# A change to a kernel

A Trainium2 kernel in raw Bass. Each change is traced through the code before it is run; then its result is given, and at the end why.

## The inputs

The reference program's inputs, by name, type and shape:

~~~text
x: float32 [1250, 768]
src: int32 [20000]
dst: int32 [20000]
edge_type_3: int32 [20000]
L0_gnn_W_fc: float32 [64, 64]
L0_gnn_attn_l: float32 [12, 64]
L0_gnn_attn_r: float32 [12, 64]
L0_gnn_W_res: float32 [64, 64]
L0_ffn_router_w: float32 [8, 768]
L0_ffn_w1: float32 [8, 768, 384]
L0_ffn_b1: float32 [8, 384]
L0_ffn_w2: float32 [8, 384, 768]
L0_ffn_b2: float32 [8, 768]
L1_gnn_W1: float32 [3, 768, 768]
L1_gnn_q1: float32 [768, 4]
L1_gnn_k1: float32 [768, 4]
L1_gnn_b1: float32 [768]
L1_gnn_W2: float32 [3, 768, 768]
L1_gnn_q2: float32 [768, 1]
L1_gnn_k2: float32 [768, 1]
L1_gnn_b2: float32 [768]
L1_ffn_g1: float32 [768]
L1_ffn_b1: float32 [768]
L1_ffn_g2: float32 [768]
L1_ffn_b2: float32 [768]
L1_ffn_Wr: float32 [768]
L1_ffn_br: float32 []
L1_ffn_Wq: float32 [768, 768]
L1_ffn_bq: float32 [768]
L1_ffn_Wk: float32 [768, 768]
L1_ffn_bk: float32 [768]
L1_ffn_Wv: float32 [768, 768]
L1_ffn_bv: float32 [768]
L1_ffn_Wo: float32 [768, 768]
L1_ffn_bo: float32 [768]
L1_ffn_Wm: float32 [768, 768]
L1_ffn_bm: float32 [768]
L1_ffn_W1: float32 [768, 384]
L1_ffn_bf1: float32 [384]
L1_ffn_W2: float32 [384, 768]
L1_ffn_bf2: float32 [768]
~~~

## The kernel

This version passes the check below. Parts that the changes do not touch are left out, as marked.

~~~python
from contextlib import ExitStack
import numpy as np
import concourse.bass as bass
from concourse import mybir
F32 = mybir.dt.float32
BF16 = mybir.dt.bfloat16
U16 = mybir.dt.uint16
I32 = mybir.dt.int32
FR = mybir.dt.float32r
ALU = mybir.AluOpType
ACT = mybir.ActivationFunctionType
AX_X = mybir.AxisListType.X
N = 1250
D = 768
E = 20000
R = 3
TP = 125
NT = N // TP
P = 128
ET = E // TP
# ... lines 21 to 24 left out
SEMAPHORES = 138
SOFTWARE_SEMAPHORES = 11
# ... lines 27 to 31 left out
class Scope:
    ROOM = 40
    def __init__(self, g, ctx):
        self.g, self.nc, self.ctx = g, g.nc, ctx
        if not g.semaphores_live and g.semaphores_used > len(g.semaphore_ids) - self.ROOM:
            g.nc.all_engine_barrier(sems_to_clear=g.semaphore_ids)
            g.semaphores_used = 0
    def sb(self, name, shape, dt=F32, side="left"):
        return self.ctx.enter_context(self.nc.sbuf_tensor(name, shape, dt, side=side))
    def ps(self, name, shape):
        return self.ctx.enter_context(self.nc.psum_tensor(name, shape, F32))
    def sem(self, name):
        handle = self.nc.alloc_semaphore(name, self.g.semaphore_ids[self.g.semaphores_used])
        self.g.semaphores_used += 1
        self.g.semaphores_live += 1
        self.ctx.callback(self.give_back, handle)
        return handle
# ... lines 49 to 53 left out
    def sems(self, name, n):
        return [self.sem(f"{name}{i}") for i in range(n)]
# ... lines 56 to 58 left out
    return bass.AP(tensor=ap.tensor, offset=offset, ap=[[0, partitions], [1, width]])
def chain(engine, sem):
    count = [0]
    def link(instruction):
        count[0] += 1
        instruction.then_inc(sem, 1)
        engine.wait_ge(sem, count[0])
# ... lines 66 to 79 left out
    def __init__(self, s):
        self.far = [s.sb(f"far{b}", [TP, N], BF16, side="right") for b in range(2)]
        self.counts = [s.sb(f"counts{i}", [TP, NT, 3 * TP], U16, side="right") for i in range(2)]
        self.far_out, self.counts_out = s.sems("far_out", 2), s.sems("counts_out", 2)
# ... lines 84 to 88 left out
def count_edges(g, x, src, dst, etype, stores):
    with ExitStack() as ctx:
        s = Scope(g, ctx)
        sb, sem = s.sb, s.sem
# ... lines 93 to 115 left out
        masks = [sb(f"masks{i}", [TP, R, N], BF16) for i in range(2)]
        sums = [s.ps(f"sums{b}", [TP, 3, 512]) for b in range(2)]
        turned = [s.ps(f"turned{b}", [TP, 512]) for b in range(2)]
# ... lines 119 to 141 left out
        def bound(engine, k, item):
            low, high = ((0, ET - 1), (4, ET + 3), (4, ET))[item]
# ... lines 144 to 360 left out
        last = pe.transpose(out[c // 3][:, (c % 3) * TP:(c % 3 + 1) * TP], rows[:, t, c * 128:(c + 1) * 128],
                            g.ident[0:TP, 0:TP])
    last.then_inc(tiled, 1)
def normalize(g, tag, src, dst, dstT, gamma=None, beta=None, eps=1e-5, beside=None, stats=None, ahead=None, stored=None):
    with ExitStack() as ctx:
# ... lines 366 to 375 left out
        rows_done, turned, copied = s.sem(f"{tag}_rows"), s.sem(f"{tag}_turned"), s.sem(f"{tag}_copied")
# ... lines 377 to 455 left out
def normalize_twice(g, x, z, n, nT, gamma, beta, keep_in, keys, eps=1e-5):
    with ExitStack() as ctx:
# ... lines 458 to 465 left out
        offset = s.sb("zn_offset", [TP, NT])
# ... lines 467 to 469 left out
        rows_done, turned, copied = s.sem("zn_rows"), s.sem("zn_turned"), s.sem("zn_copied")
# ... lines 471 to 531 left out
        last = dve.bn_stats(g.row_stats[:, t, i, :], rows[:, t, i * 384:(i + 1) * 384])
    return last
def project_gat(g, hT, w_fc, w_res, attn_l, attn_r, ft, res, ks, qd):
    H, DH = 12, 64
    with ExitStack() as ctx:
# ... lines 537 to 577 left out
        def _(pool):
            pool.memset(pair[:, :, :], 0.0).then_inc(zeroed, 1)
            pool.memset(score_w[:, :, :, :], 0.0).then_inc(zeroed, 1)
            pool.memset(ft[:, :, :, DH:DH + 1], 1.0).then_inc(zeroed, 1)
        @block.vector
        def _(dve):
# ... lines 584 to 592 left out
            for k in range(2):
                for lr in range(2):
                    first = lr * H + k
# ... lines 596 to 598 left out
            for i in range(MORE):
# ... lines 600 to 603 left out
                dve.tensor_tensor(g.far_u[:, n, :], g.far_u[:, n, :], mask[:, 2, :], op=ALU.min).then_inc(merged, 1)
            for t in range(NT):
# ... lines 606 to 613 left out
                dve.tensor_copy(qd[:, t, :], score_ps[t % 2][0:TP, H:2 * H]).then_inc(rest_out, 1)
# ... lines 615 to 617 left out
        def _(pe):
            pe.wait_ge(w_in, 96)
            for i in range(2):
                pe.transpose(out_ps[0][:, i, 0:DH], w2[:, i, :], g.ident[0:DH, 0:DH])
            pe.transpose(out_ps[0][0:DH, 2, 0:2 * H], attn[:, :], g.ident[0:2 * H, 0:2 * H]).then_inc(w_turned, 1)
# ... lines 623 to 638 left out
        def _(act):
            for t in range(NT):
                act.wait_ge(made, t + 1)
                act.activation(res[:, t, :].rearrange("p (c e) -> p c e", c=KC), chunks[t % 2][:, :, 1, :], ACT.Copy)
                act.activation(ft[:, t, :, 0:DH].rearrange("p (c k) e -> p c k e", k=2),
                               chunks[t % 2][:, :, 0, :].rearrange("p c (k e) -> p c k e", k=2),
# ... lines 645 to 651 stand in the diff
    RB = len(row)
    MB = 4
    with ExitStack() as ctx:
        s = Scope(g, ctx)
        least_all = s.sb(f"{tag}_least", [P, CH])
        least = least_all[0:TP, :]
        most = s.sb(f"{tag}_most", [TP, NT, CH])
        leaky = s.sb(f"{tag}_leaky", [TP, NT, CH])
        top = s.sb(f"{tag}_top", [TP, NT, heads])
        scoresT = s.sb(f"{tag}_rowsT", [2 * CH if score_of else CH, N])
        rowsT = scoresT[0:CH, :]
        low = s.sb(f"{tag}_low", [CH, 1])
        junk = junk or [s.sb(f"{tag}_junk{i}", [TP, N])[:, :] for i in range(2)]
        mask = [s.sb(f"{tag}_mask{i}", [P, N], BF16) for i in range(MB)] if mask_of else None
        turn_ps = s.ps(f"{tag}_turn", [2 * CH if score_of else CH, 3, 512])
        score_ps = s.ps(f"{tag}_score_ps", [TP, 512]) if score_of else None
        tile, weights = score_of or (None, None)
        in_parts = bool(score_of) and len(tile(0, 0, 1)) == 2
        STEP = TP + 1 if in_parts else TP
        weight_parts = [s.sb(f"{tag}_score_w{j}", [128, KC, 2 * CH], FR) for j in range(2)] if in_parts else None
        scored, scores_out, weights_split = s.sem(f"{tag}_scored"), s.sem(f"{tag}_scores_out"), s.sem(f"{tag}_w_split")
        turned, copied, low_done = s.sem(f"{tag}_turned"), s.sem(f"{tag}_copied"), s.sem(f"{tag}_low_done")
        out_done, low_out, least_in = s.sem(f"{tag}_rows_out"), s.sem(f"{tag}_low_out"), s.sem(f"{tag}_least_in")
        row_in, mask_in = s.sems(f"{tag}_row_in", RB), s.sems(f"{tag}_mask_in", MB)
        junked, v_chain, low_scaled = s.sem(f"{tag}_junked"), s.sem(f"{tag}_vc"), s.sem(f"{tag}_low_scaled")
# ... lines 677 to 686 left out
        def keep_shifted(act):
            act.wait_ge(out_done, 16)
            act.wait_ge(low_done, 1)
# ... lines 690 to 698 left out
        def _(pe):
            if score_of:
                if in_parts:
                    pe.wait_ge(weights_split, 2)
                for j, (t0, t1) in enumerate(groups):
                    out = turn_ps[:, j, 0:(t1 - t0) * STEP]
                    for c in range(KC):
                        if in_parts:
                            last = three(pe, out, [x[:, c, :] for x in weight_parts], tile(c, t0, t1),
                                         c == 0, c == KC - 1)
                        else:
                            last = pe.matmul(out, weights[:, c, :, :, :].rearrange("p i r h -> p (i r h)"),
                                             tile(c, t0, t1)[0], start=(c == 0), stop=(c == KC - 1))
                last.then_inc(turned, 1)
                pe.wait_ge(copied, 3)
                for t in range(NT):
                    last = pe.transpose(score_ps[:, t * 2 * CH:(t + 1) * 2 * CH], scoresT[:, t * TP:(t + 1) * TP],
                                        g.ident[0:2 * CH, 0:2 * CH])
                last.then_inc(scored, 1)
            else:
                for t in range(NT):
                    last = pe.transpose(turn_ps[:, t // 4, (t % 4) * TP:(t % 4 + 1) * TP], ks[:, t, :],
                                        g.ident[0:TP, 0:TP])
# ... lines 722 to 727 stand in the diff
                other.pool(pool)
        @block.scalar
        def _(act):
            if other:
                other.load(act)
            act.wait_ge(turned, 1)
            for j, (t0, t1) in enumerate(groups):
                act.activation(scoresT[:, t0 * TP:t1 * TP].rearrange("p (a b) -> p a b", b=TP),
                               turn_ps[:, j, 0:(t1 - t0) * STEP].rearrange("p (a b) -> p a b", b=STEP)[:, :, 0:TP],
                               ACT.Copy).then_inc(copied, 1)
            if score_of:
                act.wait_ge(scores_out, 1)
            act.activation(ks_low[:, :, :], ks[:, :, :], ACT.Copy, scale=0.2).then_inc(low_scaled, 1)
# ... lines 741 to 746 stand in the diff
                if m >= MB:
                    sp.wait_ge(junked, (m - MB + 1) * group)
                sp.dma_start(mask[m % MB][:, :], mask_of(m // NT, m % NT)).then_inc(mask_in[m % MB], 16)
            def load_rows(n):
                if n >= RB:
                    sp.wait_ge(junked, (n - RB + 1) * NT * group)
                src = bass.AP(tensor=g.rows_dram.tensor, offset=n * group * N, ap=[[0, P], [N, group], [1, N]])
                sp.dma_start(row[n % RB], src).then_inc(row_in[n % RB], 16)
# ... lines 755 to 757 left out
            if early:
                early.load(sp)
            sp.wait_ge(copied, 3)
            sp.dma_start(g.rows_dram[0:CH, :], rowsT).then_inc(out_done, 16)
            sp.wait_ge(out_done, 16)
            for n in range(RB - 1):
                load_rows(n)
            sp.wait_ge(low_done, 1)
            sp.dma_start(g.low_dram[0:CH, :], low[:, :]).then_inc(low_out, 16)
            sp.wait_ge(low_out, 16)
            sp.dma_start(least_all[:, :], rows_of(g.low_dram, P, 0, CH)).then_inc(least_in, 16)
            for n in range(NG):
                for t in range(NT if mask else 0):
                    if n * NT + t + MB < NG * NT:
                        load_masks(n * NT + t + MB)
                    if t == 0 and n + RB - 1 < NG:
# ... lines 774 to 779 stand in the diff
                sp.wait_ge(shift_out, 16)
        @block.vector
        def _(dve):
            link = chain(dve, v_chain)
            if in_parts:
                flat = weights[:, :, :, :, :].rearrange("p c i r h -> p c (i r h)")
                dve.tensor_copy(weight_parts[0][:, :, :], flat).then_inc(weights_split, 1)
                dve.wait_ge(weights_split, 1)
                dve.tensor_tensor(weight_parts[1][:, :, :], flat, weight_parts[0][:, :, :].bitcast(F32),
                                  op=ALU.subtract).then_inc(weights_split, 1)
            dve.wait_ge(copied, 3)
            dve.tensor_reduce(out=low[:, :], in_=rowsT, op=ALU.min, axis=AX_X).then_inc(low_done, 1)
            if score_of:
                dve.wait_ge(scored, 1)
# ... lines 794 to 800 stand in the diff
                    if mask:
                        dve.wait_ge(mask_in[m % MB], m // MB * 16 + 16)
                    for k in range(group):
                        i = m * group + k
                        c = n * group + k
                        if i >= 2:
                            dve.wait_ge(junked, i - 1)
                        far = mask[m % MB][0:TP, :] if mask else g.far_u[:, t, :]
                        dve.tensor_tensor_reduce(out=junk[i % 2], in0=row[n % RB][0:TP, k, :], in1=far,
                                                 scale=1.0, scalar=3 * FAR, op0=ALU.subtract, op1=ALU.max,
# ... lines 811 to 821 stand in the diff
                                       op=ALU.max))
            for r in range(rels):
                at = slice(r * heads, (r + 1) * heads)
                link(dve.tensor_tensor(shifted[:, :, 0, at], qd[:, :, at], top[:, :, :], op=ALU.subtract))
                link(dve.scalar_tensor_tensor(out=shifted[:, :, 1, at], in0=qd[:, :, at], scalar=0.2,
                                              in1=top[:, :, :], op0=ALU.mult, op1=ALU.subtract))
            dve.nop().then_inc(shift_ready, 1)
class RelationWeights:
    def __init__(self, s, g, layers, weights):
        self.g, self.layers, self.weights = g, layers, weights
        self.qk = [s.sb(f"relw_qk{n}", [128, KC, 2, q.shape[1]]) for n, (w, q, k) in enumerate(layers)]
        self.chunk = [s.sb(f"relw_chunk{i}", [128, D]) for i in range(2)]
        self.wT = [s.sb(f"relw_wT{i}", [128, KC, 128]) for i in range(2)]
        self.turn_ps = [s.ps(f"relw_turn{i}", [128, 2, 512]) for i in range(2)]
        self.out_ps = s.ps("relw_out", [128, 512])
        self.qk_in, self.chunk_in = s.sem("relw_qk_in"), s.sems("relw_chunk_in", 2)
        self.turned, self.copied, self.made = s.sem("relw_turned"), s.sem("relw_copied"), s.sem("relw_made")
        self.taken = s.sem("relw_taken")
        self.steps = [(n, r, c) for n in range(len(layers)) for r in range(R) for c in range(KC)]
    def load_chunk(self, act, i):
        n, r, c = self.steps[i]
        act.dma_start(self.chunk[i % 2][:, :], self.layers[n][0][r, c * 128:(c + 1) * 128, :]
# ... lines 844 to 853 left out
    def tensor(self, pe):
        pe.wait_ge(self.qk_in, 32 * len(self.layers))
        for i in range(len(self.steps) + 1):
            if i < len(self.steps):
                pe.wait_ge(self.chunk_in[i % 2], i // 2 * 16 + 16)
                if i >= 2:
                    pe.wait_ge(self.copied, i - 1)
                for f in range(KC):
                    last = pe.transpose(self.turn_ps[i % 2][:, f // 3, (f % 3) * 128:(f % 3 + 1) * 128],
                                        self.chunk[i % 2][:, f * 128:(f + 1) * 128], self.g.ident[:, :])
                last.then_inc(self.turned, 1)
            if i >= 1:
                n, r, c = self.steps[i - 1]
                H2 = 2 * self.weights[n].shape[4]
                at = (r * KC + c) * H2
                if n >= 1 and r == 0 and c == 0:
                    pe.wait_ge(self.taken, n)
                pe.wait_ge(self.copied, i)
                for f in range(KC):
                    last = pe.matmul(self.out_ps[:, at:at + H2], self.wT[(i - 1) % 2][:, f, :],
                                     self.qk[n][:, f, :, :].rearrange("p i h -> p (i h)"),
                                     start=(f == 0), stop=(f == KC - 1))
                last.then_inc(self.made, 1)
    def scalar(self, act):
        for i in range(len(self.steps)):
            act.wait_ge(self.turned, i + 1)
# ... lines 880 to 883 left out
            act.activation(self.wT[i % 2][:, :, :].rearrange("p (a b) d -> p a (b d)", a=2),
                           self.turn_ps[i % 2][:, :, 0:384], ACT.Copy).then_inc(self.copied, 1)
            if (i + 1) % (R * KC) == 0:
                n = i // (R * KC)
                H = self.weights[n].shape[4]
# ... lines 889 to 896 left out
class RelationValues:
    def __init__(self, s, g, tag, hT, w, b, bias):
        self.g, self.hT, self.w, self.b, self.bias = g, hT, w, b, bias
        self.bias_in, self.ends_set = s.sem(f"{tag}_bias_in"), s.sem(f"{tag}_ends_set")
        self.w_sb = [s.sb(f"{tag}_w{i}", [128, KC, D]) for i in range(2)]
        self.stage = [s.sb(f"{tag}_stage{i}", [P, D]) for i in range(3)]
        self.out_ps = [s.ps(f"{tag}_out{i}", [TP, 2, 512]) for i in range(2)]
        self.w_in, self.made, self.out = s.sems(f"{tag}_w_in", 2), s.sem(f"{tag}_made"), s.sem(f"{tag}_taken")
        self.sent = s.sems(f"{tag}_sent", 3)
# ... lines 906 to 917 left out
    def tensor(self, pe):
        for n in range(R * NT):
            r, t = divmod(n, NT)
            if t == 0:
                pe.wait_ge(self.w_in[r % 2], r // 2 * 16 + 16)
            if n >= 2:
                pe.wait_ge(self.out, n - 1)
            if n == R * NT - 4:
                self.turn_late(pe)
            for a in range(2):
                for c in range(KC):
                    last = pe.matmul(self.out_ps[n % 2][:, a, 0:384], self.hT[:, c, t * TP:(t + 1) * TP],
                                     self.w_sb[r % 2][:, c, a * 384:(a + 1) * 384], start=(c == 0), stop=(c == KC - 1))
            last.then_inc(self.made, 1)
# ... lines 932 to 955 left out
class WideRelationValues:
    HALF = D // 2
    def __init__(self, s, g, tag, parts, w, b, bias, stage):
        self.g, self.parts, self.w, self.b, self.bias, self.stage = g, parts, w, b, bias, stage
        self.raw = [s.sb(f"{tag}_raw{i}", [128, KC, self.HALF]) for i in range(2)]
        self.w_parts = [[s.sb(f"{tag}_w{i}{j}", [128, KC, self.HALF], FR) for j in range(2)] for i in range(2)]
        self.out_ps = [s.ps(f"{tag}_out{i}", [TP, 512]) for i in range(4)]
        self.bias_in, self.bias_added = s.sem(f"{tag}_bias_in"), s.sem(f"{tag}_bias_added")
        self.raw_in, self.high, self.low = s.sems(f"{tag}_raw_in", 2), s.sem(f"{tag}_high"), s.sem(f"{tag}_low")
        self.made, self.out = s.sem(f"{tag}_made"), s.sem(f"{tag}_out_taken")
        self.sent, self.ends_set = s.sems(f"{tag}_sent", 4), s.sem(f"{tag}_ends_set")
        self.halves = [(r, a) for r in range(R) for a in range(2)]
# ... lines 968 to 989 left out
    def tensor(self, pe):
        for n in range(len(self.halves) * NT):
            k, t = divmod(n, NT)
            if t == 0:
                pe.wait_ge(self.high, k + 1)
                pe.wait_ge(self.low, k + 1)
            if n >= 4:
                pe.wait_ge(self.out, n - 3)
            if n == len(self.halves) * NT - 8:
                self.turn_late(pe)
            for c in range(KC):
                last = three(pe, self.out_ps[n % 4][:, 0:self.HALF], [x[:, c, t, 0:TP] for x in self.parts],
                             [x[:, c, :] for x in self.w_parts[k % 2]], c == 0, c == KC - 1)
            last.then_inc(self.made, 1)
# ... lines 1004 to 1039 left out
class EarlyCounts:
    def __init__(self, s, g, tag):
        self.g = g
        self.tiles = [s.sb(f"{tag}_counts{i}", [P, KEYS], U16) for i in range(2)]
        self.loaded = s.sems(f"{tag}_counts_in", 2)
# ... lines 1045 to 1048 left out
def attend(g, tag, heads, width, ks, ks_low, shifted, finish, h_out, early):
    CH = ks.shape[2]
    rels = CH // heads
    BANKS, PAIRS, HALF = 8, NT // 2, NT // 2
# ... lines 1053 to 1055 left out
    with ExitStack() as ctx:
        s = Scope(g, ctx)
        rows_all = [s.sb(f"{tag}_rows{i}", [P, rels, 2, N]) for i in range(2)]
        rows = [x[0:TP, :, :, :] for x in rows_all]
        high = [s.sb(f"{tag}_high{i}", [TP, N]) for i in range(5)]
        lowb = [s.sb(f"{tag}_lowb{i}", [TP, N]) for i in range(3)]
# ... lines 1062 to 1068 left out
        acc = s.ps(f"{tag}_acc", [TP, BANKS, 512])
        rows_in = [s.sems(f"{tag}_rows_in{i}", rels) for i in range(2)]
        exp_done, max_done, wts_done, wts_used = (s.sem(f"{tag}_{n}") for n in ("exp", "max", "wts", "wts_used"))
# ... lines 1072 to 1086 left out
        def _(pe):
            pe.wait_ge(ones, VB)
            for i, (h, t, r) in enumerate(steps):
                first, final = i % per_head == 0, i % per_head == per_head - 1
# ... lines 1091 to 1100 left out
        def _(act):
# ... lines 1102 to 1106 left out
            for i, (h, t, r) in enumerate(steps):
# ... lines 1108 to 1117 left out
                act.activation(lowb[i % LB][:, :], rows[h % 2][:, r, 1, :], ACT.Exp,
                               bias=ks_low[:, t, c:c + 1]).then_inc(exp_done, 1)
# ... lines 1120 to 1122 left out
        def _(dve):
# ... lines 1124 to 1149 left out
            def larger(i):
                dve.wait_ge(exp_done, i + 1)
                dve.tensor_tensor(high[i % HB][:, :], high[i % HB][:, :], lowb[i % LB][:, :],
                                  op=ALU.max).then_inc(max_done, 1)
            larger(0)
            for i, (h, t, r) in enumerate(steps):
# ... lines 1156 to 1160 left out
                dve.wait_ge(max_done, i + 1)
                dve.scalar_tensor_tensor(out=wts[i % HB][:, :], in0=high[i % HB][:, :], scalar=1.0,
                                         in1=counts_of(i), op0=ALU.min, op1=ALU.mult).then_inc(wts_done, 1)
# ... lines 1164 to 1174 left out
        def _(sp):
            def load_rows(h, r):
                src = bass.AP(tensor=g.shift_dram.tensor, offset=(r * heads + h) * N, ap=[[0, P], [CH * N, 2], [1, N]])
                sp.dma_start(rows_all[h % 2][:, r, :, :], src).then_inc(rows_in[h % 2][r], 16)
            def load_counts(n):
                if n >= CB:
                    sp.wait_ge(wts_done, (n - CB + 1) * rels)
# ... lines 1182 to 1190 left out
            load_rows(0, 0)
            load_values(0)
            for r in range(1, rels):
                load_rows(0, r)
                load_values(r)
            for i, (h, t, r) in enumerate(steps):
# ... lines 1197 to 1202 left out
                    load_counts(n + CB - 1)
                if i % per_head >= 6 and i % per_head < 6 + rels and h + 1 < heads:
                    if h:
                        sp.wait_ge(exp_done, h * per_head)
                    load_rows(h + 1, i % per_head - 6)
        @block.gpsimd
# ... lines 1209 to 1215 stand in the diff
    pieces = [(0, 512), (512, 1024), (1024, N)]
    steps = [(h, t) for h in range(H) for t in range(NT)]
    COPY, TURN, TAKE = 3, 5, 7
# ... lines 1219 to 1230 stand in the diff
        shares = s.sb(f"{tag}_shares", [TP, NT, DV])
# ... lines 1232 to 1239 stand in the diff
        zeroed, cleared = s.sem(f"{tag}_zeroed"), s.sem(f"{tag}_cleared")
        fills = ([g.sorted_dram[k * P:(k + 1) * P, :] for k in range(SLOT_TILES + 2)]
                 + [g.slot_dram[k * P:(k + 1) * P, :] for k in range(2 * N // P, SLOT_TILES)])
        block = s.block()
        wts = high
        @block.tensor
        def _(pe):
            for t in range(NT):
# ... lines 1248 to 1254 stand in the diff
                    pe.wait_ge(taken, h)
                for d in range(NT):
                    last = pe.transpose(back[:, d // HALF, (d % HALF) * WIDTH:(d % HALF + 1) * WIDTH],
# ... lines 1258 to 1263 stand in the diff
                for b, (c0, c1) in enumerate(pieces):
                    last = pe.matmul(acc[h % 2][0:WIDTH, b, 0:c1 - c0], ft[:, t, h, :], wts[i % HB][:, c0:c1],
                                     start=(t == 0), stop=(t == NT - 1))
                last.then_inc(multiplied, 1)
                if t == TURN and h >= 1:
                    turn_sums(h - 1)
# ... lines 1270 to 1279 stand in the diff
                    act.wait_ge(sums_turned, h)
# ... lines 1281 to 1286 stand in the diff
                    act.wait_ge(multiplied, i - HB + 1)
                if i >= LB:
                    act.wait_ge(max_done, i - LB + 1)
                act.activation(high[i % HB], rows[h % 2][:, 0, :], ACT.Exp, bias=ks[:, t, h:h + 1])
                act.activation(lowb[i % LB], rows[h % 2][:, 1, :], ACT.Exp,
                               bias=ks_low[:, t, h:h + 1]).then_inc(exp_done, 1)
# ... lines 1293 to 1296 left out
        def _(dve):
            link = chain(dve, v_chain)
            def larger(i):
                dve.wait_ge(exp_done, i + 1)
                dve.tensor_tensor(high[i % HB], high[i % HB], lowb[i % LB],
                                  op=ALU.max).then_inc(max_done, 1)
            def take_out(h):
# ... lines 1304 to 1308 left out
                link(dve.tensor_tensor(shares[:, :, :].rearrange("p (a d) w -> p a d w", a=2), by_tile[:, :, :, 0:DV],
                                       recip[:, :].rearrange("p (a d) -> p a d", a=2).unsqueeze(3)
                                       .to_broadcast([TP, 2, HALF, DV]), op=ALU.mult))
                at = slice(h * DV, (h + 1) * DV)
                dve.tensor_tensor(res[:, :, at], res[:, :, at], shares[:, :, :], op=ALU.add).then_inc(taken, 1)
            larger(0)
            for i, (h, t) in enumerate(steps):
                if i + 1 < len(steps):
                    larger(i + 1)
                dve.wait_ge(max_done, i + 1)
                dve.scalar_tensor_tensor(out=wts[i % HB], in0=high[i % HB], scalar=1.0,
                                         in1=g.counts_u[:, t, :], op0=ALU.min, op1=ALU.mult).then_inc(wts_done, 1)
                if t == TAKE and h >= 1:
                    take_out(h - 1)
            take_out(H - 1)
            dve.wait_ge(taken, H)
        @block.sync
        def _(sp):
# ... lines 1327 to 1338 stand in the diff
            sp.wait_ge(cleared, 16 * len(fills))
        @block.gpsimd
        def _(pool):
            pool.memset(zeros[:, :], 0.0).then_inc(zeroed, 1)
def attend_wide(g, tag, ks, ks_low, shifted, room, finish):
    CH = ks.shape[2]
    SPAN = 4
    units = [(d, min(d + SPAN, NT)) for d in range(0, NT, SPAN)]
    W = SPAN * TP
    COLS = D + 2
    pieces = [(0, 512), (512, COLS)]
    steps = [(u, r, t) for u in range(len(units)) for t in range(NT) for r in range(CH)]
    per_unit = NT * CH
    with ExitStack() as ctx:
        s = Scope(g, ctx)
        flat = room[:, :, :].rearrange("p t d -> p (t d)")
        rows_all = [flat[:, i * 2 * CH * W:(i + 1) * 2 * CH * W].rearrange("p (r i w) -> p r i w", r=CH, i=2)
                    for i in range(2)]
        rows = [x[0:TP, :, :, :] for x in rows_all]
        high = [s.sb(f"{tag}_high{i}", [TP, W]) for i in range(4)]
        lowb = [s.sb(f"{tag}_lowb{i}", [TP, W]) for i in range(3)]
        HB, LB, PB = len(high), len(lowb), 3
        wts = high
# ... lines 1362 to 1368 left out
        acc = s.ps(f"{tag}_acc", [TP, SPAN, 2, 512])
        rows_in, counts_in, value_in = s.sems(f"{tag}_rows_in", 2), s.sems(f"{tag}_counts_in", NT), s.sems(f"{tag}_value_in", 3)
        exp_done, max_done, wts_done = s.sem(f"{tag}_exp"), s.sem(f"{tag}_max"), s.sem(f"{tag}_wts_done")
# ... lines 1372 to 1388 left out
        def _(pe):
            for i, (u, r, t) in enumerate(steps):
                d0, d1 = units[u]
                first, final = i % per_unit == 0, i % per_unit == per_unit - 1
# ... lines 1393 to 1402 left out
        def _(act):
            act.wait_ge(ends, 3)
            def weigh(i):
# ... lines 1406 to 1414 left out
                act.activation(lowb[i % LB][:, 0:w], rows[u % 2][:, r, 1, 0:w], ACT.Exp,
                               bias=ks_low[:, t, r:r + 1]).then_inc(exp_done, 1)
# ... lines 1417 to 1429 left out
        def _(dve):
# ... lines 1431 to 1446 left out
            def weigh(i):
# ... lines 1448 to 1451 left out
                dve.tensor_tensor(high[i % HB][:, 0:w], high[i % HB][:, 0:w], lowb[i % LB][:, 0:w],
                                  op=ALU.max).then_inc(max_done, 1)
                dve.wait_ge(max_done, i + 1)
# ... lines 1455 to 1457 left out
                dve.scalar_tensor_tensor(out=wts[i % HB][:, 0:w], in0=high[i % HB][:, 0:w], scalar=1.0,
                                         in1=by_relation, op0=ALU.min, op1=ALU.mult).then_inc(wts_done, 1)
            weigh(0)
            for i, (u, r, t) in enumerate(steps):
# ... lines 1462 to 1465 left out
                dve.tensor_tensor(value_parts[i % PB][1][:, :], values[i % 3][:, :],
                                  value_parts[i % PB][0][:, :].bitcast(F32), op=ALU.subtract).then_inc(value_low, 1)
                dve.wait_ge(wts_high, i + 1)
                dve.tensor_tensor(parts_of(wts_parts[i % PB][1], w), by_tile(wts[i % HB], w),
                                  parts_of(wts_parts[i % PB][0], w).bitcast(F32), op=ALU.subtract).then_inc(wts_low, 1)
# ... lines 1471 to 1475 left out
        def _(sp):
            def load_rows(u):
                d0, d1 = units[u]
                w = (d1 - d0) * TP
                for r in range(CH):
                    src = bass.AP(tensor=g.shift_dram.tensor, offset=r * N + d0 * TP, ap=[[0, P], [CH * N, 2], [1, w]])
                    sp.dma_start(rows_all[u % 2][:, r, :, 0:w], src).then_inc(rows_in[u % 2], 16)
            load_rows(0)
            for i, (u, r, t) in enumerate(steps):
# ... lines 1485 to 1491 left out
                if i % per_unit == 4 and u >= 1 and u + 1 < len(units):
                    sp.wait_ge(exp_done, u * per_unit)
# ... lines 1494 to 1499 left out
def gat_layer(g, x, src, dst, etype, w_fc, w_res, attn_l, attn_r, layers, weights):
    nc = g.nc
    H, DH = 12, 64
    stored = ExitStack()
    stores = CountStores(Scope(g, stored))
    count_edges(g, x, src, dst, etype, stores)
    with ExitStack() as ctx:
        s = Scope(g, ctx)
        ks = s.sb("gat_ks", [TP, NT, H])
        qd = s.sb("gat_qd", [TP, NT, H])
        ks_low = s.sb("gat_ks_low", [TP, NT, H])
        shifted = s.sb("gat_shifted", [TP, NT, 2, H])
        res = s.sb("gat_res", [TP, NT, D])
        with ExitStack() as inner:
            si = Scope(g, inner)
            ft = si.sb("gat_ft", [TP, NT, H, DH + 1])
            with ExitStack() as inmost:
                hT = Scope(g, inmost).sb("gat_hT", [128, KC, N])
# ... lines 1518 to 1529 stand in the diff
        def _(dve):
            for t in range(NT):
                dve.scalar_tensor_tensor(out=g.x[:, t, :], in0=res[:, t, :], scalar=0.0, in1=g.x[:, t, :],
                                         op0=ALU.max, op1=ALU.add).then_inc(added, 1)
            dve.wait_ge(added, NT)
def scratch(g):
# ... lines 1536 to 1538 left out
    g.rows_dram = nc.dram_tensor("rows_dram", (24, N), F32).ap()
    g.shift_dram = nc.dram_tensor("shift_dram", (24, N), F32).ap()
# ... lines 1541 to 1547 left out
class ExpertWeights:
    def __init__(self, s, w1, w2):
        X, rows, F = w1.shape
        self.size = rows // 128 * F
        self.sources = (w1, w2)
        self.raw = [s.sb(f"moe_raw{n}", [128, self.size]) for n in range(2)]
        self.parts = [[s.sb(f"moe_w{n}{j}", [128, 2 * self.size], FR) for j in range(2)] for n in range(2)]
        self.zeros = s.sb("moe_zeros", [128, self.size])
# ... lines 1556 to 1561 left out
    def split(self, pool, n, e, high_done, high_count, ready):
        high, low = self.parts_of(n, e)
        pool.tensor_tensor(high, self.raw[n][:, :], self.zeros[:, :], op=ALU.add).then_inc(high_done, 1)
        pool.wait_ge(high_done, high_count)
        pool.tensor_tensor(low, self.raw[n][:, :], high.bitcast(F32), op=ALU.subtract).then_inc(ready, 1)
class RouterLogits:
    def __init__(self, s, g, hT, router_w, logit_ps, expert_weights, first_in):
        X = router_w.shape[0]
        self.g, self.hT, self.router_w, self.logit_ps, self.X = g, hT, router_w, logit_ps, X
        self.expert_weights, self.first_in = expert_weights, first_in
        self.rw = s.sb("logit_w", [X, D])
        self.rwT = s.sb("logit_wT", [128, KC, X])
        self.rows = s.sb("logit_rows", [X, N])
        self.row_ps = s.ps("logit_row", [X, 3, 512])
        self.w_in, self.w_turned, self.w_copied = s.sem("logit_w_in"), s.sem("logit_w_turned"), s.sem("logit_w_copied")
        self.high, self.low = s.sem("logit_high"), s.sem("logit_low")
        self.rows_made, self.rows_out, self.made = s.sem("logit_rows_made"), s.sem("logit_rows_out"), s.sem("logit_made")
# ... lines 1579 to 1586 left out
    def make_high(self, act, t):
        for n in range(2):
            if t == 4 * n + 4:
                if n == 0:
                    act.wait_ge(self.first_in, 32)
                act.activation(self.expert_weights.parts_of(n, 0)[0], self.expert_weights.raw[n][:, :],
                               ACT.Copy).then_inc(self.high, 1)
    def make_low(self, dve):
        for n in range(2):
            dve.wait_ge(self.high, n + 1)
            high, low = self.expert_weights.parts_of(n, 0)
# ... lines 1598 to 1607 left out
    def tensor(self, pe, t, copied):
        for k, (a, b) in enumerate(TOKENS):
            if t != (b - 1) // TP:
                continue
            if k == 0:
                pe.wait_ge(self.w_copied, 1)
            pe.wait_ge(copied, 2 * (t + 1))
            for c in range(KC):
                last = pe.matmul(self.row_ps[:, k, 0:b - a], self.rwT[:, c, :], self.hT[:, c, a:b],
                                 start=(c == 0), stop=(c == KC - 1))
            last.then_inc(self.rows_made, 1)
# ... lines 1619 to 1630 left out
def route(g, logit_ps, X, gate, rank, expert_weights):
    with ExitStack() as ctx:
# ... lines 1633 to 1636 left out
        before = s.sb("route_before", [TP, X, X])
        top = s.sb("route_top", [TP, NT])
        v_chain, before_done, shifted, exp_done = s.sem("route_vc"), s.sem("route_before_done"), s.sem("route_shifted"), s.sem("route_exp")
# ... lines 1640 to 1678 left out
    pe.matmul(out, still[0], moving[0], start=first, stop=False)
    pe.matmul(out, still[0], moving[1], start=False, stop=False)
    return pe.matmul(out, still[1], moving[0], start=False, stop=final)
SLOT_TILES = -(-2 * N // P) + 8
def assign_slots(g, h, rank, gate, x_experts, slots, gates, b2, gateT, table_i):
    X = x_experts
    with ExitStack() as ctx:
# ... lines 1686 to 1690 left out
        total = s.sb("slot_total", [TP, NT + 1, X])
# ... lines 1692 to 1699 left out
        after = s.sb("slot_after", [1, X - 1, SLOT_TILES])
# ... lines 1701 to 1801 left out
def experts(g, b1, expert_weights, table):
    X, F = b1.shape
    FC = F // 128
    with ExitStack() as ctx:
# ... lines 1806 to 1808 left out
        rows = [s.sb(f"moe_rows{u}", [P, D]) for u in range(2)]
        rowsT = [[s.sb(f"moe_rowsT{u}{j}", [128, KC, P], FR) for j in range(2)] for u in range(2)]
# ... lines 1811 to 1813 left out
        turn_ps = s.ps("moe_turn", [128, 2, 512])
# ... lines 1815 to 1818 left out
        rows_in, turned, high_out, low_out = s.sems("moe_rows_in", 2), s.sem("moe_turned"), s.sem("moe_high_out"), s.sem("moe_low_out")
# ... lines 1820 to 1954 left out
        def _(act):
            def load_rows(i, u):
                act.dma_start(rows[u][:, :], g.sorted_dram[bass.ds((i * 2 + u) * P, P), :]).then_inc(rows_in[u], 16)
# ... lines 1958 to 1989 left out
def combine(g, slots, gates):
    with ExitStack() as ctx:
        s = Scope(g, ctx)
        rows = [s.sb(f"comb_rows{i}", [TP, D]) for i in range(6)]
        stats_done = s.sem("comb_stats")
        rows_in, added = [s.software_sem(f"comb_rows_in{i}") for i in range(6)], s.sem("comb_added")
# ... lines 1996 to 2019 left out
def moe_layer(g, router_w, w1, b1, w2, b2):
    X = router_w.shape[0]
    with ExitStack() as ctx:
# ... lines 2023 to 2026 left out
        with ExitStack() as both:
            expert_weights = ExpertWeights(Scope(g, both), w1, w2)
            with ExitStack() as inner:
                si = Scope(g, inner)
# ... lines 2031 to 2044 left out
    return bass.AP(tensor=g.far_dram.tensor, offset=r * N + t * TP * R * N, ap=[[R * N, P], [1, N]])
# ... lines 2046 to 2049 left out
        turned, copied, low_out, ends_set = (s.sem(f"parts_{x}") for x in ("turned", "copied", "low_out", "ends_set"))
# ... lines 2051 to 2080 left out
def rgat_layers(g, w1, b1, w2, b2, weights):
    with ExitStack() as ctx:
# ... lines 2083 to 2085 left out
        for layer, (tag, w) in enumerate((("rg1", w1), ("rg2", w2))):
            H = weights[layer].shape[4]
# ... lines 2088 to 2128 left out
QT = PICKED // 2
HEADS = 12
DH = D // HEADS
class KeyWeights:
    def __init__(self, s, wk, w_sb):
        self.wk, self.w_sb, self.w_in = wk, w_sb, s.sem("pick_wk_in")
# ... lines 2135 to 2143 left out
        junk = free[:, 4 * N + D:4 * N + 3 * D].rearrange("p (a d) -> p a d", a=2)
# ... lines 2145 to 2151 left out
        total = s.sb("pick_total", [TP, 1])
        ps = s.ps("pick_ps", [128, 512])
        turn_ps = [s.ps(f"pick_turn{i}", [QT, 512]) for i in range(2)]
# ... lines 2155 to 2160 left out
        small_in, ready, scored, turned, score_out, srow_in = (
            s.sem(f"pick_{x}") for x in ("small_in", "ready", "scored", "turned", "score_out", "srow_in"))
        weighed, ranked, v_chain, dots, copied = (
            s.sem(f"pick_{x}") for x in ("weighed", "ranked", "vc", "dots", "copied"))
# ... lines 2165 to 2295 left out
        weights = {"mix": 0, "value": 1, "query": 2}
# ... lines 2297 to 2362 left out
        total = s.sb("att_total", [QT, len(units)])
# ... lines 2364 to 2370 left out
        turn_ps = s.ps("att_turn", [TP, 512])
# ... lines 2372 to 2374 left out
        scored, topped, exp_done, scaled, turned, turned_out = (
            s.sem(f"att_{x}") for x in ("scored", "topped", "exp", "scaled", "turned", "turned_out"))
# ... lines 2377 to 2511 left out
class FeedWeights:
    def __init__(self, s, g, w1, b1, w2, b2):
        self.g, self.sources = g, (w1, b1, w2, b2)
        F = w1.shape[1]
        self.up_w = s.sb("ff_up_w", [128, KC, F])
        self.down_w = s.sb("ff_down_w", [128, F // 128, D])
        self.b1_cols = s.sb("ff_b1", [128, F // 128])
        self.b2_row = s.sb("ff_b2", [1, D])
        self.up_in, self.down_in, self.x_in = s.sem("ff_up_in"), s.sem("ff_down_in"), s.sem("ff_x_in")
# ... lines 2521 to 2602 left out
            keep = sa.sb("keep", [TP, NT])
# ... lines 2604 to 2633 left out
    total = SEMAPHORES + SOFTWARE_SEMAPHORES
    first = min(i for i in free if all(k in free for k in range(i, i + total)))
# ... lines 2636 to 2639 left out
        g.ident = s.sb("ident", [128, 128])
# ... lines 2641 to 2650 left out
            g.far_u = sf.sb("far_u", [TP, NT, N], BF16)
# ... lines 2652 to 2671 left out
~~~

## The check

Each version is built for the chip and then run in the instruction-level simulator with its race detector on. The run must end, and the outputs must be finite and agree with the reference within bounds. A version can fail by a data race, a semaphore race, a deadlock, NaN or inf, wrong values, a read of memory that it has not written, or a refusal by the build. The simulator fills memory that was never written with NaN and refuses most reads of bytes that still belong to an earlier tile.

## Change 1, to the kernel above

~~~diff
--- before.py
+++ after.py
@@ -645,7 +645,7 @@
                                ACT.Copy).then_inc(values_out, 1)
             act.wait_ge(values_out, NT)
 def greatest(g, tag, heads, group, row, mask_of, ks, qd, ks_low, shifted, score_of=None, beside=None,
-             junk=None, early=None):
+             junk=None, early=None, heads_first=None):
     CH = ks.shape[2]
     rels = CH // heads
     NG = CH // group
@@ -722,6 +722,9 @@
                 last.then_inc(turned, 1)
             if other:
                 other.tensor(pe)
+            if heads_first:
+                pe.wait_ge(copied, 3)
+                heads_first.tensor(pe, turn_ps)
         if other:
             @block.gpsimd
             def _(pool):
@@ -741,6 +744,11 @@
             if other:
                 other.scalar(act)
             act.wait_ge(low_scaled, 1)
+            if heads_first:
+                act.wait_ge(out_done, 16)
+                act.wait_ge(low_done, 1)
+                heads_first.keep(act, turn_ps, rowsT)
+                heads_first.exponentials(act, junked, CH * NT)
         @block.sync
         def _(sp):
             def load_masks(m):
@@ -774,6 +782,8 @@
                         load_rows(n + RB - 1)
                 if not mask and n + RB - 1 < NG:
                     load_rows(n + RB - 1)
+            if heads_first:
+                heads_first.load_rows(sp, rowsT)
             if score_of:
                 sp.wait_ge(shift_copied, 3)
                 sp.dma_start(g.shift_dram[0:2 * CH, :], scoresT[:, :]).then_inc(shift_out, 16)
@@ -794,7 +804,23 @@
                 parts = score_ps[:, 0:NT * 2 * CH].rearrange("p (t i c) -> p t i c", i=2, c=CH)
                 dve.tensor_copy(qd[:, :, :], parts[:, :, 1, :])
                 dve.tensor_copy(ks[:, :, :], parts[:, :, 0, :]).then_inc(scores_out, 1)
+            def bounded(a, b):
+                all_tiles = least[:, a:b].unsqueeze(1).to_broadcast([TP, NT, b - a])
+                link(dve.tensor_tensor(most[:, :, a:b], most[:, :, a:b], all_tiles, op=ALU.max))
+                link(dve.tensor_tensor(most[:, :, a:b], most[:, :, a:b], qd[:, :, a:b], op=ALU.add))
+                link(dve.scalar_tensor_tensor(out=leaky[:, :, a:b], in0=most[:, :, a:b], scalar=0.2,
+                                              in1=most[:, :, a:b], op0=ALU.mult, op1=ALU.max))
+            first = heads_first.HEADS if heads_first else 0
             for n in range(NG):
+                if first and n == first:
+                    dve.wait_ge(junked, first * NT)
+                    dve.wait_ge(least_in, 16)
+                    bounded(0, first)
+                    dve.tensor_tensor(heads_first.shifted[:, :, 0, :], qd[:, :, 0:first], leaky[:, :, 0:first],
+                                      op=ALU.subtract)
+                    link(dve.scalar_tensor_tensor(out=heads_first.shifted[:, :, 1, :], in0=qd[:, :, 0:first], scalar=0.2,
+                                                  in1=leaky[:, :, 0:first], op0=ALU.mult, op1=ALU.subtract))
+                    dve.nop().then_inc(heads_first.ready, 1)
                 dve.wait_ge(row_in[n % RB], n // RB * 16 + 16)
                 for t in range(NT):
                     m = n * NT + t
@@ -811,11 +837,7 @@
                                                  accum_out=most[:, t, c:c + 1]).then_inc(junked, 1)
             dve.wait_ge(junked, CH * NT)
             dve.wait_ge(least_in, 16)
-            all_tiles = least[:, :].unsqueeze(1).to_broadcast([TP, NT, CH])
-            link(dve.tensor_tensor(most[:, :, :], most[:, :, :], all_tiles, op=ALU.max))
-            link(dve.tensor_tensor(most[:, :, :], most[:, :, :], qd[:, :, :], op=ALU.add))
-            link(dve.scalar_tensor_tensor(out=leaky[:, :, :], in0=most[:, :, :], scalar=0.2, in1=most[:, :, :],
-                                          op0=ALU.mult, op1=ALU.max))
+            bounded(first, CH)
             link(dve.tensor_copy(top[:, :, :], leaky[:, :, 0:heads]))
             for r in range(1, rels):
                 link(dve.tensor_tensor(top[:, :, :], top[:, :, :], leaky[:, :, r * heads:(r + 1) * heads],
@@ -1209,7 +1231,48 @@
         def _(pool):
             for i in range(VB):
                 pool.memset(stream[i][:, width:width + 1], 1.0).then_inc(ones, 1)
-def attend_narrow(g, tag, ks, ks_low, shifted, ft, res):
+class EarlyHeads:
+    HEADS, STEPS = 2, 2
+    def __init__(self, s, g, tag, ks, ks_low):
+        self.g, self.ks, self.ks_low = g, ks, ks_low
+        G = self.HEADS
+        self.rows_all = [s.sb(f"{tag}_rows{i}", [P, 2, N]) for i in range(G)]
+        self.lowb_all = [s.sb(f"{tag}_lowb{i}", [P, N]) for i in range(self.STEPS)]
+        self.shifted = s.sb(f"{tag}_early_shifted", [TP, NT, 2, G])
+        masks = g.far_u[:, :, :].rearrange("p t n -> p (t n)").bitcast(F32)
+        self.high = [masks[:, i * N:(i + 1) * N] for i in range(NT // 2)]
+        self.rows_in, self.exp_done = s.sems(f"{tag}_rows_in", G), s.sem(f"{tag}_exp")
+        self.ready, self.turned = s.sem(f"{tag}_early_ready"), s.sem(f"{tag}_early_turned")
+        self.copied, self.out = s.sem(f"{tag}_early_copied"), s.sem(f"{tag}_early_out")
+    def tensor(self, pe, turn_ps):
+        G = self.HEADS
+        pe.wait_ge(self.ready, 1)
+        for t in range(NT):
+            last = pe.transpose(turn_ps[0:2 * G, t // 4, (t % 4) * TP:(t % 4 + 1) * TP],
+                                self.shifted[:, t, :, :].rearrange("p a c -> p (a c)"), self.g.ident[0:TP, 0:TP])
+        last.then_inc(self.turned, 1)
+    def keep(self, act, turn_ps, rowsT):
+        act.wait_ge(self.turned, 1)
+        for j, (t0, t1) in enumerate(((0, 4), (4, 8), (8, NT))):
+            act.activation(rowsT[0:2 * self.HEADS, t0 * TP:t1 * TP], turn_ps[0:2 * self.HEADS, j, 0:(t1 - t0) * TP],
+                           ACT.Copy).then_inc(self.copied, 1)
+    def exponentials(self, act, junked, total):
+        for t in range(self.STEPS):
+            act.wait_ge(junked, total - NT + 2 * t + 2)
+            if t == 0:
+                act.wait_ge(self.rows_in[0], 16)
+            act.activation(self.high[t], self.rows_all[0][0:TP, 0, :], ACT.Exp, bias=self.ks[:, t, 0:1])
+            act.activation(self.lowb_all[t][0:TP, :], self.rows_all[0][0:TP, 1, :], ACT.Exp,
+                           bias=self.ks_low[:, t, 0:1]).then_inc(self.exp_done, 1)
+    def load_rows(self, sp, rowsT):
+        G, shift_dram = self.HEADS, self.g.shift_dram
+        sp.wait_ge(self.copied, 3)
+        sp.dma_start(shift_dram[0:2 * G, :], rowsT[0:2 * G, :]).then_inc(self.out, 16)
+        sp.wait_ge(self.out, 16)
+        for h in range(G):
+            src = bass.AP(tensor=shift_dram.tensor, offset=h * N, ap=[[0, P], [G * N, 2], [1, N]])
+            sp.dma_start(self.rows_all[h][:, :, :], src).then_inc(self.rows_in[h], 16)
+def attend_narrow(g, tag, ks, ks_low, shifted, ft, res, early):
     H = ks.shape[2]
     WIDTH = ft.shape[3]
     DV = WIDTH - 1
@@ -1219,12 +1282,11 @@
     HALF = NT // 2
     with ExitStack() as ctx:
         s = Scope(g, ctx)
-        rows_all = [s.sb(f"{tag}_rows{i}", [P, 2, N]) for i in range(2)]
+        rows_all = early.rows_all
         rows = [x[0:TP, :, :] for x in rows_all]
-        shiftedT = rows[1][0:2 * H, 0, :]
-        masks = g.far_u[:, :, :].rearrange("p t n -> p (t n)").bitcast(F32)
-        high = [masks[:, i * N:(i + 1) * N] for i in range(NT // 2)]
-        lowb = [s.sb(f"{tag}_lowb{i}", [TP, N])[:, :] for i in range(4)]
+        shiftedT = s.sb(f"{tag}_shiftedT", [2 * H, N])[:, :]
+        high = early.high
+        lowb = [x[0:TP, :] for x in early.lowb_all] + [s.sb(f"{tag}_lowb{i}", [TP, N])[:, :] for i in range(early.STEPS, 4)]
         HB, LB = len(high), len(lowb)
         sumsT = s.sb(f"{tag}_sumsT", [WIDTH, N])
         recip = s.sb(f"{tag}_recip", [TP, NT])
@@ -1232,8 +1294,8 @@
         acc = [s.ps(f"{tag}_acc{i}", [128, 3, 512]) for i in range(2)]
         back = s.ps(f"{tag}_back", [TP, 2, 512])
         turned, copied, rows_out = s.sem(f"{tag}_turned"), s.sem(f"{tag}_copied"), s.sem(f"{tag}_rows_out")
-        rows_in = s.sems(f"{tag}_rows_in", 2)
-        exp_done, max_done, wts_done = s.sem(f"{tag}_exp"), s.sem(f"{tag}_max"), s.sem(f"{tag}_wts_done")
+        rows_in = early.rows_in
+        exp_done, max_done, wts_done = early.exp_done, s.sem(f"{tag}_max"), s.sem(f"{tag}_wts_done")
         multiplied, sums_out, sums_turned = s.sem(f"{tag}_multiplied"), s.sem(f"{tag}_sums_out"), s.sem(f"{tag}_sums_turned")
         taken, v_chain = s.sem(f"{tag}_taken"), s.sem(f"{tag}_vc")
         zeros = s.sb(f"{tag}_zeros", [P, D])
@@ -1248,7 +1310,6 @@
                 last = pe.transpose(acc[1][0:2 * H, t // 4, (t % 4) * TP:(t % 4 + 1) * TP],
                                     shifted[:, t, :, :].rearrange("p a c -> p (a c)"), g.ident[0:TP, 0:TP])
             last.then_inc(turned, 1)
-            pe.wait_ge(copied, 2)
             def turn_sums(h):
                 pe.wait_ge(sums_out, h + 1)
                 if h >= 1:
@@ -1258,6 +1319,8 @@
                                         sumsT[:, d * TP:(d + 1) * TP], g.ident[0:WIDTH, 0:WIDTH])
                 last.then_inc(sums_turned, 1)
             for i, (h, t) in enumerate(steps):
+                if t == 0 and h == 1:
+                    pe.wait_ge(copied, 2)
                 if t == 0 and h >= 2:
                     pe.wait_ge(sums_out, h - 1)
                 pe.wait_ge(wts_done, i + 1)
@@ -1270,10 +1333,11 @@
             turn_sums(H - 1)
         @block.scalar
         def _(act):
-            act.wait_ge(turned, 1)
-            act.activation(shiftedT[:, 0:8 * TP].rearrange("p (a b) -> p a b", a=2), acc[1][0:2 * H, 0:2, 0:4 * TP],
-                           ACT.Copy).then_inc(copied, 1)
-            act.activation(shiftedT[:, 8 * TP:N], acc[1][0:2 * H, 2, 0:2 * TP], ACT.Copy).then_inc(copied, 1)
+            def copy_shifted():
+                act.wait_ge(turned, 1)
+                act.activation(shiftedT[:, 0:8 * TP].rearrange("p (a b) -> p a b", a=2), acc[1][0:2 * H, 0:2, 0:4 * TP],
+                               ACT.Copy).then_inc(copied, 1)
+                act.activation(shiftedT[:, 8 * TP:N], acc[1][0:2 * H, 2, 0:2 * TP], ACT.Copy).then_inc(copied, 1)
             def copy_sums(h):
                 act.wait_ge(multiplied, (h + 1) * NT)
                 if h >= 1:
@@ -1281,6 +1345,10 @@
                 act.activation(sumsT[:, :], acc[h % 2][0:WIDTH, :, :].rearrange("p a b -> p (a b)")[:, 0:N],
                                ACT.Copy).then_inc(sums_out, 1)
             for i, (h, t) in enumerate(steps):
+                if i < early.STEPS:
+                    continue
+                if i == early.STEPS + 4:
+                    copy_shifted()
                 if t == 0:
                     act.wait_ge(rows_in[h % 2], h // 2 * 16 + 16)
                 if i >= HB:
@@ -1327,12 +1395,11 @@
             sp.wait_ge(copied, 2)
             sp.dma_start(g.rows_dram[0:2 * H, :], shiftedT).then_inc(rows_out, 16)
             sp.wait_ge(rows_out, 16)
-            for h in range(H):
-                if h >= 2:
-                    sp.wait_ge(exp_done, (h - 1) * NT)
+            for h in range(early.HEADS, H):
+                sp.wait_ge(exp_done, (h - 1) * NT)
                 src = bass.AP(tensor=g.rows_dram.tensor, offset=h * N, ap=[[0, P], [H * N, 2], [1, N]])
                 sp.dma_start(rows_all[h % 2][:, :, :], src).then_inc(rows_in[h % 2], 16)
-                if h == 1:
+                if h == 2:
                     sp.wait_ge(zeroed, 1)
                     for fill in fills:
                         sp.dma_start(fill, zeros[:, :]).then_inc(cleared, 16)
@@ -1518,12 +1585,13 @@
                 normalize(g, "gat_ln", g.x, res, hT, stats=g.row_stats, stored=stores)
                 stored.close()
                 project_gat(g, hT, w_fc, w_res, attn_l, attn_r, ft, res, ks, qd)
+            early = EarlyHeads(si, g, "gat2", ks, ks_low)
             with ExitStack() as inmost:
                 sm = Scope(g, inmost)
-                row = [sm.sb(f"gat_row{i}", [P, 1, N])[:, :, :] for i in range(3)]
+                row = [x[:, :].unsqueeze(1) for x in early.lowb_all] + [sm.sb("gat_row2", [P, 1, N])[:, :, :]]
                 greatest(g, "gat", H, 1, row, None, ks, qd, ks_low, shifted,
-                         beside=lambda sc: RelationWeights(sc, g, layers, weights))
-            attend_narrow(g, "gat2", ks, ks_low, shifted, ft, res)
+                         beside=lambda sc: RelationWeights(sc, g, layers, weights), heads_first=early)
+            attend_narrow(g, "gat2", ks, ks_low, shifted, ft, res, early)
         added = s.sem("gat_added")
         block = s.block()
         @block.vector
~~~

### Trace

1. Hunks in order.
   - `greatest` gains `heads_first`.
   - PE adds `wait copied 3` and transposes into `turn_ps`.
   - ACT adds waits on `out_done` and `low_done`, then `keep` (writes `rowsT`) and `exponentials` (writes `high`, `lowb_all`).
   - SP adds `heads_first.load_rows` (`shift_dram`, `rows_all`).
   - DVE gains `bounded(a, b)` and a block at n == 2; the tail becomes `bounded(first, CH)`.
   - New `EarlyHeads`: two `[P,2,N]` tiles, two `[P,N]`, one small tile, 7 semaphores, views of `far_u`.
   - `attend_narrow` takes rows, high, two lowb, `rows_in` and `exp_done` from it. `shiftedT` gets its own tile.
   - The PE wait on `copied` moves to h == 1. ACT skips steps 0 and 1 and copies the shifted rows at i == 6. SP starts at h = 2, with the fills at h == 2.
   - `gat_layer` makes `early` in `si`; row slots 0 and 1 are `early.lowb_all`.

2. DVE at n == 2. It waits `junked` 20, and n = 0,1 gave 2*10 = 20 increments, so `most[:, :, 0:2]` is written. `least_in` 16 comes from SP before SP's main loop, after `low_done`, which DVE raises before this loop. `bounded(0, 2)` links all three operations, so each read follows a wait on `v_chain`. The first write of `heads_first.shifted` has no increment. Is PE ordered after it? The second write is linked, and VectorE is strict FIFO by the Trainium skill's PSUM page (engine versus sequencer instructions). The second's completion on `v_chain` therefore covers the first, and the nop comes after that wait. A nop alone would not signal completion, but here `link` has waited first. Closed.

3. The DVE tail. `bounded(2, 12)` covers `most` and `leaky` columns 2..11; columns 0..1 of `leaky` were done at n == 2. `top` copies `leaky[:, :, 0:12]`, and with rels = 1 no further maximum is taken. So early `qd - leaky` and `0.2*qd - leaky` equal what `shifted` gets for heads 0 and 1. With `first` = 0 the other callers get `bounded(0, CH)`, as before.

4. PE in `greatest`. `turn_ps` is [12, 3, 512] and the output is [0:4], with bank t//4 and columns up to 500. ACT's earlier reads are closed by `pe.wait_ge(copied, 3)`. PSUM holds 3 + 2*2 + 1 = 8 banks, so the `relw` tiles sit in other banks. Does PE hang? It first runs `other.tensor`, which needs ACT's `other.scalar`; ACT runs that before `keep`. PE then needs `ready`, which DVE raises at n == 2 from SP's loads alone. SP's `load_rows(3)` waits `junked` 10, and no SP wait in the loop depends on PE's or ACT's new work. There is no cycle.

5. `keep` overwrites `rowsT[0:4]`. Its old readers are the DMA to `rows_dram`, closed by `out_done` 16, and the DVE minimum, closed by `low_done` 1. The three copies cover tiles 0-3, 4-7 and 8-9. SP waits `self.copied` 3, writes `shift_dram[0:4]` and waits 16. It then reads row h and, through step `G * N`, row h + 2. The layout "(a c)" gives a*2 + c, so h and h+2 are the plain and the 0.2 row. Correct.

6. `exponentials` t = 0: wait `junked` 120 - 10 + 2 = 112. `high[0]` is 5000 bytes of `far_u`, mask tiles 0 and 1 (2500 bytes each). The last readers are row 11 with t = 0,1, which are increments 111 and 112. At t = 1 the wait is 114 and `high[1]` is tiles 2 and 3. Both counts match exactly.

7. Does `lowb_all` still hold a live score row? Slot 0 carried rows 0,3,6,9 and slot 1 rows 1,4,7,10. Row 11 uses slot 2, `gat_row2`. Row 10 is last read at increment 110 < 112. The DMAs that filled these slots were waited by DVE through `row_in`, before the increments ACT waits on. No later load touches slots 0 or 1: n stops at 11. Closed.

8. Inputs of the exponentials: `rows_in[0]` 16 is waited at t = 0. `ks` comes from `project_gat`, and `ks_low` is closed by `act.wait_ge(low_scaled, 1)`. Both activations read and write SBUF with 125 partitions. `x[:, :].unsqueeze(1)` gives [P,1,N], as the row slot needs for `[0:TP, k, :]` and for the 3-dimensional DMA source.

9. End of the `greatest` block. The DMA of `rows_all[1]` may still be in flight. Its tile and semaphore belong to `si`, so they outlive the block, and ACT waits `rows_in[1]` 16 at h = 1, t = 0. The last exponential's outputs are reached only through `exp_done`, and its tiles stay allocated. `rowsT` lies in a freed scope, but SP has waited `self.copied` and `self.out`.

10. `attend_narrow` counts. `exp_done` enters at 2, and `larger(0)` and `larger(1)` wait 1 and 2. ACT starts at i = 2, giving 3. At i = 4, `lowb[0]` waits `max_done` 1; at i = 5, `high[0]` waits `multiplied` 1. Skipped steps 0 and 1 had no recycling waits, and their `rows_in[0]` wait was made by ACT in the other block. At h = 2 SP waits `exp_done` 10, reloads `rows_all[0]`, and ACT waits `rows_in[0]` at 2//2*16 + 16 = 32. At h = 11: SP waits 100, and ACT waits `rows_in[1]` at 5*16 + 16 = 96, i.e. early load plus h = 3,5,7,9,11 = 6 loads. Correct.

11. The moved `copied` wait. The transposes fill `acc[1]`; h = 0 writes only `acc[0]`, whose banks are others. PE first writes `acc[1]` for data at h == 1, t == 0, after `pe.wait_ge(copied, 2)`. ACT copies at i == 6, before any wait that depends on h = 1. `shiftedT` no longer overlaps `rows[1]`, which now holds live data. Before h = 2 SP needs `copied` 2 and then `exp_done` 10, both supplied by ACT in h = 0. The fills at h == 2 run once, so `cleared` still reaches its count.

12. Semaphores. `Scope` resets the ids only when none is live, and `early` keeps 7 live through `greatest` and `attend_narrow`. Printed allocations from there: 7, `greatest` 19 plus those in its left-out lines (the shift ones), `relw` 7, `attend_narrow` 12, `gat_added` 1, about 50. With ids used up to 88 at that point it fits in 138. The count before depends on left-out lines of `count_edges`, `normalize` and `project_gat`; it cannot be formed, and nothing printed shows an overflow.

13. SBUF in `greatest`, per partition, with usable about 208 KiB by the Trainium skill's SBUF page.
    - Assumed or printed long-lived: ident 512, x 30720, row_stats about 480, far_u 25000, counts_u 25000 if 2-byte, relation weights under 1000, ks/qd/ks_low/shifted 2400, res 30720, ft 31200. About 147000.
    - Early 20000 + 10000 + 160 = 30160; row2 5000; `greatest` 48 + 3*480 + 5000 + 4 + 10000 = 16492; relw chunk and wT 12288 plus a small qk.
    - Total about 211200, near 1600 bytes below the limit. Some declarations are left out, so this is tight rather than settled. `attend_narrow` needs about 177200 + 25672 = 202872, which is lower.

14. Weighing. No ordering, count or value fault was found. The riskiest new access is ACT writing `high[t]` over masks that DVE is still scanning; `act.wait_ge(junked, total - NT + 2 * t + 2)` closes it. What remains is a refusal for space or for semaphore ids, both resting on unprinted declarations. The forecast is a pass.

Verdict before the run: it passes the check (chance of passing: 79 in 100).

### Result

The version passed the check. It also gave the right result on a Trainium2 chip.

## Why change 1 passed

A near version deadlocked:

~~~text
DeadlockException: Deadlock detected!
simulate(): machine quiescent with 17 timeline(s) still parked — deadlock:
  core 0 I-5804: parked on SemWait { wait: SyncWait { sync_type: semaphore, id: 197, ant_name: Some("gat2_copied"), wait_mode: sem_ge_imm, wait_value: Some(2), wait_reg: None }, receive_overhead_ns: 12 }
  core 0 I-6448: parked on SemWait { wait: SyncWait { sync_type: semaphore, id: 201, ant_name: Some("gat2_multiplied"), wait_mode: sem_ge_imm, wait_value: Some(1), wait_reg: None }, receive_overhead_ns: 4 }
[cut]
~~~

From that version to this one:

~~~diff
--- before.py
+++ after.py
@@ -1311,5 +1311,4 @@
                                     shifted[:, t, :, :].rearrange("p a c -> p (a c)"), g.ident[0:TP, 0:TP])
             last.then_inc(turned, 1)
-            pe.wait_ge(copied, 2)
             def turn_sums(h):
                 pe.wait_ge(sums_out, h + 1)
~~~

The easiest place to break was the start of `attend_narrow`. `copy_shifted()` now runs only at `i == early.STEPS + 4`, which is i = 6. Before that, at i = 5, ACT must reuse `high[0]` (HB = 5) and waits `act.wait_ge(multiplied, i - HB + 1)`, that is 1. Only PE's first group of matmuls raises `multiplied`.

PE can reach that group because `pe.wait_ge(copied, 2)` now stands under `if t == 0 and h == 1`. Head 0 writes only `acc[0]`, while the shifted transposes lie in `acc[1]`, first overwritten at head 1. The wait therefore still protects the data ACT copies.

The near version kept the same wait ahead of the step loop as well. Its message shows one timeline parked on `gat2_copied` at 2 (I-5804) and another on `gat2_multiplied` at 1 (I-6448). By the code these are PE before any matmul and ACT at i = 5, one step short of the copy. Each needs the other. The rule comes from the code: a wait must not precede the work that the increment it awaits depends on.

The other new hazard, exponentials written over the masks, is closed by `act.wait_ge(junked, total - NT + 2 * t + 2)`: 112 and 114 are exactly the last reads of each pair of mask tiles.

The trace in hindsight. The forecast was right. Steps 10 and 11 decide it: i = 5 needs `multiplied` 1, and the `copied` wait is met only at h == 1. They never joined the two into the cycle that the near version shows, and step 14 ranks the mask overwrite as riskiest instead.

Step 4 is false in "raises at n == 2 from SP's loads alone". DVE also waits `least_in` 16, which SP issues after `copied` 3 (ACT, after PE's first transposes) and `low_done`. Those precede the new work, so no cycle follows.

Steps 12 and 13 rested on left-out declarations. The pass settles both doubts: the space and the semaphore ids suffice. The counts in steps 6, 7 and 10 recount correctly.

To carry over. When a copy is moved later in one engine's loop, list every wait that engine meets before it, and check that the engine waiting for the copy does not hold back the increments those waits need. Then place the consumer's wait just before the first overwrite of the copied banks.
